# A change to a kernel

A Trainium2 kernel in Tile for eight cores. Each change is traced through the code before it is run; then its result is given, and at the end why.

## The inputs

From the reference program:

~~~python
kernel_name = 'mk_adaln_d1_jaxref_r8_2129ae'
~~~

The reference program's inputs, by name, type and shape, before any split over the cores:

~~~text
L0_attn_x: bfloat16 [32, 256, 128]
L0_attn_conv_w: bfloat16 [4, 1, 128]
L0_attn_conv_b: bfloat16 [128]
L0_attn_Wp: bfloat16 [128, 128]
L0_attn_bp: bfloat16 [128]
L0_attn_Ws: bfloat16 [128, 64]
L0_attn_bs: bfloat16 [64]
L0_attn_A_log: bfloat16 [64]
L0_attn_dt_log: bfloat16 [64]
L0_attn_Wo: bfloat16 [64, 128]
L0_attn_bo: bfloat16 [128]
L0_ffn_Wr: bfloat16 [128, 64]
L0_ffn_br: bfloat16 [64]
L0_ffn_Wup: bfloat16 [64, 128, 32]
L0_ffn_bup: bfloat16 [64, 32]
L0_ffn_Wgate: bfloat16 [64, 128, 32]
L0_ffn_bgate: bfloat16 [64, 32]
L0_ffn_Wdown: bfloat16 [64, 32, 128]
L0_ffn_bdown: bfloat16 [64, 128]
L0_c: bfloat16 [32, 128]
L0_wmod: bfloat16 [128, 768]
~~~

## The kernel

This version passes the check below.

~~~python
from contextlib import ExitStack
import numpy as np
import concourse.bass as bass
from concourse import mybir
F32 = mybir.dt.float32
BF = mybir.dt.bfloat16
I32 = mybir.dt.int32
AF = mybir.ActivationFunctionType
OP = mybir.AluOpType
AX = mybir.AxisListType
ET = mybir.EngineType
GRID = [-2.2, -1.5, -0.8, -0.5, -0.2, -0.13, -0.075, -0.048,
        -0.015, 0.019, 0.063, 0.2, 0.3, 0.46, 1.0, 1.9]
K = len(GRID)
KV, KP = 9, 1
GROUPS = [list(range(8))]
VIA_ACT = (1, 3, 5, 7, 9, 11, 13)
LNEXP = "natural_log_exp_and_others"
SILU = "silu_and_others"
def input_shard_spec():
    eight = ("core_a", "core_b", "hbm")
    return {"L0_attn_x": (eight, None, None), "L0_c": (eight, None)}
def kernel(tc, ins, outs):
    nc = tc.nc
    V, S, G, T = nc.vector, nc.scalar, nc.gpsimd, nc.tensor
    out = outs[0]
    x = ins["L0_attn_x"]
    with tc.sbuf_pool(name="w", bufs=1) as wp, tc.sbuf_pool(name="rot", bufs=3) as rot, \
            ExitStack() as stack, tc.tile_pool(name="dr", bufs=1, space=bass.MemoryType.DRAM) as dr, \
            tc.manual_schedule(engines={ET.PE, ET.Activation, ET.DVE, ET.Pool, ET.SP}):
        def sb(name, shape, dt=F32):
            return wp.tile(shape, dt, name=name)
        psa = tc.psum_pool(name="psa", bufs=1)
        pools = [psa.__enter__()]
        def bank(name, n=512, dt=F32, tag="a", bufs=7):
            return pools[0].tile([128, n], dt, name=name, tag=tag, bufs=bufs)
        def big(name):
            return pools[1].tile([128, 2, 512], F32, name=name, tag="big", bufs=2)
        def one(name):
            return pools[1].tile([128, 512], F32, name=name, tag="one", bufs=2)
        def small(name, n=512, dt=F32):
            return pools[1].tile([128, n], dt, name=name, tag="sm", bufs=2) if len(pools) > 1 else bank(name, n, dt)
        def row(name):
            return ins[name].rearrange("(o n) -> o n", o=1)
        class Gather:
            def __init__(self, dst):
                self.dst = dst
                self.ctx = tc.collective(replica_groups=GROUPS, shared_outs=[dst], sems=1)
                self.cc = self.ctx.__enter__()
                self.n = 0
            def send(self, dst, src):
                self.cc.remote_dma_broadcast_einops(dst, src, remote_sem=self.cc.sems[0], repeat="R p f -> S p R f")
                self.n += 16
            def wait(self):
                self.cc.wait_inc(self.cc.sems[0], self.n, acquire=[self.dst])
                self.ctx.__exit__(None, None, None)
        S.preload_act_table_set(LNEXP)
        y, a, g = nc.sync, nc.scalar, nc.gpsimd
        rowsA = sb("rowsA", [16, 128], BF)
        V.memset(rowsA[:], 0.0)
        epst = sb("epst", [128, 1])
        V.memset(epst[:], 1e-5)
        xs = sb("xs", [128, 4, 2, 128], BF)
        rowsB = sb("rowsB", [32, 128], BF)
        rowsC = sb("rowsC", [4, 128], BF)
        wmod = sb("wmod", [128, 768], BF)
        wpj = sb("wpj", [128, 2, 64], BF)
        ws = sb("ws", [128, 64], BF)
        wo2 = sb("wo2", [128, 128], BF)
        wr = sb("wr", [128, 64], BF)
        br1 = sb("br1", [1, 64], BF)
        bob = sb("bob", [1, 128], BF)
        bdn = sb("bdn", [128, 128], BF)
        wup = sb("wup", [128, 16, 4, 32], BF)
        wgt = sb("wgt", [128, 16, 4, 32], BF)
        wdn = sb("wdn", [128, 16, 128], BF)
        a.dma_start(out=rowsC[:], in_=ins["L0_c"][:, :])
        for half, eng in ((0, y), (1, a)):
            eng.dma_start(out=xs[:, 2 * half:2 * half + 2].rearrange("p b j d -> p b (j d)"),
                          in_=x[2 * half:2 * half + 2].rearrange("b (p j) d -> p b (j d)", j=2))
        y.dma_start(out=wmod[:], in_=ins["L0_wmod"][:, :])
        y.dma_start(out=rowsA[0:4, :], in_=ins["L0_attn_conv_w"].rearrange("k o d -> (k o) d"))
        a.dma_start(out=rowsA[4:5, :], in_=row("L0_attn_conv_b"))
        y.dma_start(out=rowsA[5:7, 0:64], in_=ins["L0_attn_bp"].rearrange("(c n) -> c n", c=2))
        a.dma_start(out=rowsA[7:8, 0:64], in_=row("L0_attn_bs"))
        y.dma_start(out=rowsA[8:9, 0:64], in_=row("L0_attn_A_log"))
        a.dma_start(out=rowsA[9:10, 0:64], in_=row("L0_attn_dt_log"))
        y.dma_start(out=wpj[:], in_=ins["L0_attn_Wp"].rearrange("d (c n) -> d c n", c=2))
        y.dma_start(out=ws[:], in_=ins["L0_attn_Ws"][:, :])
        y.dma_start(out=wo2[0:64, :], in_=ins["L0_attn_Wo"][:, :])
        y.dma_start(out=wo2[64:128, :], in_=ins["L0_attn_Wo"][:, :])
        y.dma_start(out=bob[:], in_=row("L0_attn_bo"))
        y.dma_start(out=br1[:], in_=row("L0_ffn_br"))
        y.dma_start(out=wr[:], in_=ins["L0_ffn_Wr"][:, :])
        y.dma_start(out=rowsB[0:16, :].rearrange("g (e h) -> g e h", e=4), in_=ins["L0_ffn_bup"].rearrange("(e g) h -> g e h", e=4))
        y.dma_start(out=rowsB[16:32, :].rearrange("g (e h) -> g e h", e=4), in_=ins["L0_ffn_bgate"].rearrange("(e g) h -> g e h", e=4))
        for e in range(4):
            sl = slice(e * 16, e * 16 + 16)
            y.dma_start(out=wup[:, :, e, :], in_=ins["L0_ffn_Wup"][sl].rearrange("g d h -> d g h"))
            y.dma_start(out=wgt[:, :, e, :], in_=ins["L0_ffn_Wgate"][sl].rearrange("g d h -> d g h"))
        for e in range(4):
            y.dma_start(out=wdn[e * 32:e * 32 + 32], in_=ins["L0_ffn_Wdown"][e * 16:e * 16 + 16].rearrange("g h d -> h g d"))
        for h in range(2):
            y.dma_start(out=bdn[h * 64:h * 64 + 64, :], in_=ins["L0_ffn_bdown"][:, :])
        iot = sb("iot", [128, 128], I32)
        G.iota(iot[:], [[1, 128]], base=128, channel_multiplier=-1)
        ones1 = sb("ones1", [1, 512], BF)
        G.memset(ones1[:], 1.0)
        warm = sb("warm", [128, 512], BF)
        G.memset(warm[:], 0.0)
        hT = sb("hT", [128, 4, 260], BF)
        G.memset(hT[:, :, 0:3], 0.0)
        addc = sb("addc", [128, 24])
        G.memset(addc[:], 0.0)
        G.memset(addc[:, 4:8], 1.0)
        G.memset(addc[:, 12:16], 1.0)
        onesf = sb("onesf", [128, 128])
        G.memset(onesf[:], 1.0)
        identb = sb("identb", [128, 128], BF)
        V.tensor_scalar(identb[:], iot[:], 128.0, None, OP.is_equal)
        m64 = sb("m64", [128, 128], I32)
        V.tensor_single_scalar(m64[:], iot[:], 63, OP.bitwise_and)
        hsum = sb("hsum", [128, 128], F32)
        V.tensor_scalar(hsum[:], m64[:], 0.0, None, OP.is_equal)
        identf = sb("identf", [128, 128], F32)
        V.tensor_scalar(identf[:], iot[:], 128.0, None, OP.is_equal)
        def ln_stats(mv, st, src):
            for i in range(4):
                V.bn_stats(st[:, i, :], src(i))
            for i in range(4):
                V.bn_aggr(mv[:, i, :], st[:, i, :])
        def ln_rs(rs, mv):
            S.activation(rs[:], mv[:, :, 1], AF.Ln, bias=epst[:, 0:1])
            S.activation(rs[:], rs[:], AF.Exp, scale=-0.5)
        def ln_nm(nm, mv, rs):
            V.scalar_tensor_tensor(nm[:], mv[:, :, 0], -1.0, rs[:], OP.mult, OP.mult)
        L = {}
        for n in ("a0", "a1", "b0", "b1"):
            L[n] = (sb("mv" + n, [128, 4, 2]), sb("st" + n, [128, 4, 6]), sb("rs" + n, [128, 4]), sb("nm" + n, [128, 4]))
        wps = bank("wps", tag="heat", bufs=1)
        def heat(n):
            for i in range(n):
                T.matmul(wps[:], lhsT=warm[:, 0:128], rhs=warm[:], start=True, stop=True)
        def bn(mv, st, src):
            for i in range(4):
                V.bn_stats(st[:, i, :], src(i))
        def aggr(mv, st):
            for i in range(4):
                V.bn_aggr(mv[:, i, :], st[:, i, :])
        def srcx(half):
            return lambda i: xs[:, 2 * half + i // 2, i % 2, :]
        (mv0, st0, rs0, nm0), (mv1, st1, rs1, nm1) = L["a0"], L["a1"]
        heat(5)
        cpc = small("cpc", 4, BF)
        T.transpose(cpc[:, 0:4], rowsC[:], identb[0:4, 0:4])
        bn(mv0, st0, srcx(0))
        cT = sb("cT", [128, 4])
        V.tensor_copy(cT[:], cpc[:, 0:4])
        sil = sb("sil", [128, 4])
        S.activation(sil[:], cT[:], AF.Exp, scale=-1.0)
        aggr(mv0, st0)
        ln_rs(rs0, mv0)
        V.tensor_scalar(sil[:], sil[:], 1.0, None, OP.add)
        V.bn_stats(st1[:, 0, :], srcx(1)(0))
        V.reciprocal(sil[:], sil[:])
        V.bn_stats(st1[:, 1, :], srcx(1)(1))
        V.tensor_tensor(sil[:], sil[:], cT[:], OP.mult)
        V.bn_stats(st1[:, 2, :], srcx(1)(2))
        V.bn_stats(st1[:, 3, :], srcx(1)(3))
        aggr(mv1, st1)
        ln_rs(rs1, mv1)
        wmf = sb("wmf", [128, 768])
        G.tensor_copy(wmf[:, 0:256], wmod[:, 0:256])
        S.copy(wmf[:, 256:512], wmod[:, 256:512])
        G.tensor_copy(wmf[:, 512:768], wmod[:, 512:768])
        mps = small("mps", 8)
        mps2 = small("mps2", 16)
        order = (0, 1, 3, 4, 2, 5)
        def modmm(js):
            for j in js:
                q = order[j]
                T.matmul((mps if j < 2 else mps2)[:, 4 * (j if j < 2 else j - 2):4 * (j if j < 2 else j - 2) + 4], lhsT=wmf[:, q * 128:(q + 1) * 128], rhs=sil[:], start=True, stop=True)
        heat(6)
        modmm((0, 1))
        heat(4)
        modc = sb("modc", [128, 24])
        ln_nm(nm0, mv0, rs0)
        xh = sb("xh", [128, 8, 128], BF)
        ptA = [bank(f"ptA{i}", 512, BF) for i in range(2)]
        def norm(eng, dst, src, rs, nm, i):
            if eng is S:
                S.activation(dst, src, AF.Identity, scale=rs[:, i:i + 1], bias=nm[:, i:i + 1])
            else:
                eng.tensor_scalar(dst, src, rs[:, i:i + 1], nm[:, i:i + 1], OP.mult, OP.add)
        for half in range(2):
            mv, st, rs, nm = L[f"a{half}"]
            if half:
                ln_nm(nm1, mv1, rs1)
            for i in range(4):
                s = 4 * half + i
                norm((V, S, V, G)[i], xh[:, s, :], xs[:, s // 2, s % 2, :], rs, nm, i)
        V.tensor_tensor(modc[:, 0:8], mps[:, 0:8], addc[:, 0:8], OP.add)
        cpa = small("cpa", 16, BF)
        T.transpose(cpa[:, 0:16], rowsA[:], identb[0:16, 0:16])
        for half in range(2):
            for i in range(4):
                b = 2 * half + i // 2
                T.transpose(ptA[b % 2][:, (b // 2) * 256 + (i % 2) * 128:(b // 2) * 256 + (i % 2) * 128 + 128],
                            xh[:, 4 * half + i, :], identb[:])
        heat(3)
        cols = sb("cols", [128, 16])
        V.tensor_copy(cols[:], cpa[:, 0:16])
        wpk = sb("wpk", [128, 4, 2, 64], BF)
        cbcol = sb("cbcol", [128, 1], BF)
        for k in (0, 1):
            G.tensor_scalar(wpk[:, k], wpj[:], cols[:, k:k + 1], 0.0, OP.mult, OP.add)
        for b in range(4):
            src = ptA[b % 2][:, (b // 2) * 256:(b // 2) * 256 + 256].rearrange("d (j p) -> d p j", j=2)
            dst = hT[:, b, 3:259].rearrange("d (p j) -> d p j", j=2)
            if b % 2 == 0:
                S.activation(dst, src, AF.Identity, scale=modc[:, 4 + b:5 + b], bias=modc[:, b:b + 1])
            else:
                V.tensor_scalar(dst, src, modc[:, 4 + b:5 + b], modc[:, b:b + 1], OP.mult, OP.add)
            if b == 1:
                for k in (2, 3):
                    V.tensor_scalar(wpk[:, k], wpj[:], cols[:, k:k + 1], None, OP.mult)
                V.tensor_copy(cbcol[:], cols[:, 4:5])
        S.preload_act_table_set("softplus")
        pB = [small("pB"), small("pC")]
        pU = small("pU")
        def proj(dst, w, k0, kn):
            for half in range(2):
                for k in range(kn):
                    T.matmul(dst[half * 64:half * 64 + 64], lhsT=w(k),
                             rhs=hT[:, 2 * half:2 * half + 2, k0 + k:k0 + k + 256],
                             start=(k == 0), stop=(k == kn - 1))
        bps = small("bps", 7)
        T.matmul(bps[:, 0:5], lhsT=hsum[:], rhs=cols[:, 5:10], start=True, stop=True)
        for c in range(2):
            for half in range(2):
                T.matmul(bps[half * 64:half * 64 + 64, 5 + c:6 + c], lhsT=wpj[:, c, :], rhs=cbcol[:], start=True, stop=True)
        proj(pB[0][:], lambda k: wpk[:, k, 0, :], 0, 4)
        modmm((4, 5, 2, 3))
        proj(pU[:], lambda k: ws[:], 3, 1)
        proj(pB[1][:], lambda k: wpk[:, k, 1, :], 0, 4)
        vec = sb("vec", [128, 7])
        V.tensor_copy(vec[:], bps[:, 0:7])
        bcv = sb("bcv", [128, 2])
        V.tensor_tensor(bcv[:], vec[:, 5:7], vec[:, 0:2], OP.add)
        spl = sb("spl", [128, 2])
        S.activation(spl[:], vec[:, 3:5], AF.Softplus)
        dec = sb("dec", [128, 1])
        V.tensor_tensor(dec[:], spl[:, 0:1], spl[:, 1:2], OP.mult)
        V.tensor_scalar(dec[:], dec[:], -1.0, 1.0, OP.mult, OP.add)
        d0 = rot.tile([128, 512], F32, name="d0", tag="tA", bufs=4)
        V.tensor_scalar(d0[:], warm[:], dec[:, 0:1], None, OP.add)
        V.memset(d0[:, 256:257], 0.0)
        V.tensor_tensor(modc[:, 8:24], mps2[:, 0:16], addc[:, 8:24], OP.add)
        gcl = sb("gcl", [128, 8])
        gtm = sb("gtm", [128, 8])
        V.tensor_scalar(gtm[:], modc[:, 16:24], 0.0, 2.0, OP.is_ge, OP.mult)
        V.scalar_tensor_tensor(gcl[:], modc[:, 16:24], -1.0, modc[:, 16:24], OP.mult, OP.max)
        V.tensor_scalar(gcl[:], gcl[:], 0.25, None, OP.max)
        V.scalar_tensor_tensor(gcl[:], gtm[:], -1.0, gcl[:], OP.add, OP.mult)
        dg = sb("dg", [128, 4, 128])
        for b in range(4):
            (G if b < 2 else V).tensor_scalar(dg[:, b, :], identf[:], gcl[:, b:b + 1], 0.0, OP.mult, OP.add)
        gps = small("gps")
        for b in range(4):
            T.matmul(gps[:, b * 128:(b + 1) * 128], lhsT=onesf[:], rhs=dg[:, b, :], start=True, stop=True)
        spB = rot.tile([128, 512], F32, name="spB", tag="tA", bufs=4)
        S.activation(spB[:], pB[0][:], AF.Softplus, bias=bcv[:, 0:1])
        gab = sb("gab", [128, 512])
        S.preload_act_table_set(SILU)
        S.copy(gab[:], gps[:])
        d1 = rot.tile([128, 512], F32, name="d1", tag="tA", bufs=4)
        V.scalar_tensor_tensor(d1[:], pU[:], vec[:, 2:3], spB[:], OP.add, OP.mult)
        stt = rot.tile([128, 512], F32, name="stt", tag="tA", bufs=4)
        V.tensor_tensor_scan(stt[:], d0[:], d1[:], 0.0, OP.mult, OP.add)
        thC = rot.tile([128, 512], F32, name="thC", tag="tA", bufs=4)
        S.activation(thC[:], pB[1][:], AF.Tanh, bias=bcv[:, 1:2])
        S.preload_act_table_set(LNEXP)
        wob = sb("wob", [128, 2, 128], BF)
        for half in range(2):
            hs = slice(half * 64, half * 64 + 64)
            V.scalar_tensor_tensor(wob[hs], wo2[hs, :].unsqueeze(1).to_broadcast([64, 2, 128]), spl[hs, 1:2],
                                   gab[hs, half * 256:half * 256 + 256].rearrange("p (b d) -> p b d", b=2),
                                   OP.mult, OP.mult)
        gbo = sb("gbo", [1, 4, 128], BF)
        G.tensor_tensor(gbo[:], gab[0:1, :].rearrange("p (b d) -> p b d", b=4),
                        bob[:].unsqueeze(1).to_broadcast([1, 4, 128]), OP.mult)
        yT = sb("yT", [128, 512], BF)
        V.tensor_tensor(yT[:], stt[:], thC[:], OP.mult)
        cpb = small("cpb", 32, BF)
        T.transpose(cpb[:, 0:32], rowsB[:], identb[0:32, 0:32])
        bug = sb("bug", [128, 32])
        heat(8)
        pidx = sb("pidx", [128, 1], I32)
        G.iota(pidx[:], [[0, 1]], base=0, channel_multiplier=1)
        jcol = sb("jcol", [128, 1])
        G.tensor_scalar(jcol[:], pidx[:], 64.0, 1.0, OP.is_ge, OP.mult)
        sgn = sb("sgn", [128, 1])
        G.tensor_scalar(sgn[:], jcol[:], 2.0, -1.0, OP.mult, OP.add)
        dcol = sb("dcol", [128, 128])
        G.tensor_scalar(dcol[:], hsum[:], sgn[:, 0:1], 0.0, OP.mult, OP.add)
        eye2 = sb("eye2", [128, 64])
        G.tensor_copy(eye2[:], hsum[:, 0:64])
        hcol = sb("hcol", [128, 2], BF)
        G.memset(hcol[:, 0:1], 1.0)
        G.memset(hcol[:, 1:2], -0.5)
        c256 = sb("c256", [1, 16], BF)
        G.memset(c256[:], 256.0)
        gf = sb("gf", [128, K])
        for i in range(K):
            G.memset(gf[:, i:i + 1], float(np.exp(GRID[i])) / 8.0)
        grid = sb("grid", [128, K + 2])
        G.memset(grid[:, 0:1], 0.0)
        G.memset(grid[:, K + 1:K + 2], 1.0)
        cd = sb("cd", [128, 2 * K + 3])
        G.memset(cd[:, 0:1], 4096.0)
        G.memset(cd[:, K + 1:K + 2], 0.0)
        V.tensor_copy(bug[:], cpb[:, 0:32])
        iota32 = sb("iota32", [128, 32])
        G.iota(iota32[:], [[1, 32]], base=1, channel_multiplier=0, allow_small_or_imprecise_dtypes=True)
        ones64 = sb("ones64", [128, 1], BF)
        G.memset(ones64[:], 1.0)
        pa = [small(f"pa{i}") for i in range(2)]
        x2 = sb("x2", [128, 2, 512])
        for half in range(2):
            hs = slice(half * 64, half * 64 + 64)
            for i in range(4):
                s = 4 * half + i
                b, j = s // 2, s % 2
                o = pa[half][:, i * 128:(i + 1) * 128]
                lhs = yT[hs, (b % 2) * 256:(b % 2) * 256 + 256].rearrange("n (p j) -> n j p", j=2)[:, j, :]
                T.matmul(o, lhsT=ones1[:, 0:128], rhs=gbo[:, b, :], start=True, stop=False)
                T.matmul(o, lhsT=lhs, rhs=wob[hs, b % 2, :], start=False, stop=True)
        xh2 = sb("xh2", [128, 8, 128], BF)
        h2T = sb("h2T", [128, 8, 128], BF)
        ptB, lg = {}, {}
        esb = sb("esb", [128, 4, 2, 64])
        psm = sb("psm", [128, 4, 2, 64])
        mx = sb("mx", [128, 2, 4])
        sme = sb("sme", [128, 2, 4])
        def resid(half):
            V.tensor_tensor(x2[:, half, :], pa[half][:], xs[:, 2 * half:2 * half + 2].rearrange("p b j d -> p (b j d)"), OP.add)
        def src2(half):
            return lambda i: x2[:, half, i * 128:(i + 1) * 128]
        def norm2(half):
            mv, st, rs, nm = L[f"b{half}"]
            ln_nm(nm, mv, rs)
            for bb in range(2):
                ptB[half, bb] = small(f"ptB{half}{bb}", 256, BF)
            for i in range(4):
                s = 4 * half + i
                norm((V, S, G, V)[i], xh2[:, s, :], src2(half)(i), rs, nm, i)
                T.transpose(ptB[half, i // 2][:, (i % 2) * 128:(i % 2) * 128 + 128], xh2[:, s, :], identb[:])
        def mod2(half, bb):
            b = 2 * half + bb
            dst = h2T[:, 2 * b:2 * b + 2, :].rearrange("d j p -> d (j p)")
            src = ptB[half, bb][:]
            if bb == 1:
                S.activation(dst, src, AF.Identity, scale=modc[:, 12 + b:13 + b], bias=modc[:, 8 + b:9 + b])
            else:
                V.tensor_scalar(dst, src, modc[:, 12 + b:13 + b], modc[:, 8 + b:9 + b], OP.mult, OP.add)
        def logits(half):
            lg[half] = small(f"lg{half}", 256)
            for i in range(4):
                s = 4 * half + i
                o = lg[half][:, i * 64:(i + 1) * 64]
                T.matmul(o, lhsT=ones1[:, 0:128], rhs=br1[:], start=True, stop=False)
                T.matmul(o, lhsT=h2T[:, s, :], rhs=wr[:], start=False, stop=True)
        def maxes(half):
            V.tensor_reduce(mx[:, half], lg[half][:].rearrange("p (k e) -> p k e", k=4), AX.X, OP.max)
            V.tensor_scalar(mx[:, half], mx[:, half], -1.0, None, OP.mult)
        def exps(half):
            for i in range(4):
                S.activation(esb[:, i, half, :], lg[half][:, i * 64:(i + 1) * 64], AF.Exp, bias=mx[:, half, i:i + 1],
                             accum_out=sme[:, half, i:i + 1])
        def softmax(half):
            V.reciprocal(sme[:, half], sme[:, half])
            V.tensor_tensor(psm[:, :, half, :], esb[:, :, half, :],
                            sme[:, half].unsqueeze(2).to_broadcast([128, 4, 64]), OP.mult)
        hh = sb("hh", [128, 16, 1024], BF)
        sua = [None] * 16
        h2f = h2T[:].rearrange("d s p -> d (s p)")
        acts = []
        for i in range(16):
            acts.append(("s", i))
            if i >= 2 and (i - 1) in VIA_ACT:
                acts.append(("p", i - 1))
        if 15 in VIA_ACT:
            acts.append(("p", 15))
        dves = [(i, t) for i in range(16) if i not in VIA_ACT for t in range(2)]
        apend, vpend, gts = [], [], {}
        def a_mm():
            k, i = acts.pop(0)
            w = wup if k == "s" else wgt
            p = big(f"pa{k}{i}")
            for t in range(2):
                T.matmul(p[:, t], lhsT=w[:, i].rearrange("d e h -> d (e h)"), rhs=h2f[:, t * 512:(t + 1) * 512],
                         start=True, stop=True)
            apend.append((k, i, p[:].rearrange("p t n -> p (t n)")))
        def a_ev():
            k, i, p = apend.pop(0)
            if k == "s":
                sua[i] = rot.tile([128, 1024], BF, name=f"su{i}", tag="su", bufs=10)
                S.activation(sua[i][:], p, AF.Silu, bias=bug[:, i:i + 1])
            else:
                gts[i] = rot.tile([128, 1024], BF, name="gt", bufs=4)
                S.activation(gts[i][:], p, AF.Identity, bias=bug[:, 16 + i:17 + i])
            return k, i
        def p_mul(eng, i):
            eng.tensor_tensor(hh[:, i, :], gts[i][:], sua[i][:], OP.mult)
        def v_mm():
            i, t = dves.pop(0)
            p = one(f"pv{i}{t}")
            T.matmul(p[:], lhsT=wgt[:, i].rearrange("d e h -> d (e h)"), rhs=h2f[:, t * 512:(t + 1) * 512],
                     start=True, stop=True)
            vpend.append((i, t, p))
        def v_ev():
            i, t, p = vpend.pop(0)
            sl = slice(t * 512, t * 512 + 512)
            V.scalar_tensor_tensor(hh[:, i, sl], p[:], bug[:, 16 + i:17 + i], sua[i][:, sl], OP.add, OP.mult)
        def ffn(steps):
            for c in steps.replace(" ", ""):
                if c == "a":
                    a_mm()
                elif c == "v":
                    v_mm()
                elif c == "V":
                    v_ev()
                else:
                    k, i = a_ev()
                    if k == "p":
                        p_mul(G, i)
        ev1 = sb("ev1", [128, 8, 1])
        ex1 = Gather(ev1[:])
        (mv0, st0, rs0, nm0), (mv1, st1, rs1, nm1) = L["b0"], L["b1"]
        resid(0)
        bn(mv0, st0, src2(0))
        aggr(mv0, st0)
        ln_rs(rs0, mv0)
        resid(1)
        heat(5)
        norm2(0)
        bn(mv1, st1, src2(1))
        mod2(0, 1)
        mod2(0, 0)
        aggr(mv1, st1)
        ln_rs(rs1, mv1)
        logits(0)
        heat(3)
        norm2(1)
        maxes(0)
        exps(0)
        mod2(1, 0)
        mod2(1, 1)
        logits(1)
        softmax(0)
        m8 = sb("m8", [128, 2, 8])
        pz = sb("pz", [128, 64])
        V.max(m8[:, 0, :], psm[:, 0, 0, :])
        V.match_replace(pz[:], m8[:, 0, :], psm[:, 0, 0, :], -1.0)
        maxes(1)
        exps(1)
        V.max(m8[:, 1, :], pz[:])
        q1 = small("q1", 1)
        T.matmul(q1[:], lhsT=onesf[:], rhs=m8[:, 1, 7:8], start=True, stop=True)
        vl = sb("vl", [128, 1])
        V.tensor_scalar(vl[:], q1[:], 1.0 / 128.0, None, OP.mult)
        ex1.send(ev1[:], vl[:])
        ex1.wait()
        S.preload_act_table_set(SILU)
        softmax(1)
        psa.__exit__(None, None, None)
        pools.append(stack.enter_context(tc.psum_pool(name="psb", bufs=2, reuse_waits="tile")))
        vb = sb("vb", [128, 1])
        V.tensor_reduce(vb[:], ev1[:].rearrange("p r f -> p (r f)"), AX.X, OP.add)
        V.tensor_scalar(grid[:, 1:K + 1], gf[:], vb[:, 0:1], 0.9999999, OP.mult, OP.min)
        ev2 = sb("ev2", [128, 8, K])
        ex2 = Gather(ev2[:])
        ffn("aavv")
        cl = small("cl")
        src = psm[:].rearrange("p k h e -> p (k h e)")
        kinds = [V] * KV + [G] * KP + [S] * (K - KV - KP)
        for i in sorted(range(K), key=lambda i: (0.4 * i if kinds[i] is V else 1.4 * (i - KV + 1) if kinds[i] is G else 0.62 * (i - KV - KP + 1))):
            eng = kinds[i]
            mk = rot.tile([128, 4, 128], BF, name="mk" + ("S" if eng is S else "V"), tag="mk" + ("S" if eng is S else "V"), bufs=6)
            dst = mk[:].rearrange("p k m -> p (k m)")
            if eng is S:
                S.activation(dst, src, AF.Sign, bias=grid[:, i + 1:i + 2], scale=-1.0)
            else:
                eng.tensor_scalar(dst, src, grid[:, i + 1:i + 2], 1.0, OP.is_ge, OP.mult)
            T.matmul(cl[:, 256:512], lhsT=warm[:, 0:128], rhs=warm[:, 0:256], start=True, stop=True)
            for k in range(4):
                T.matmul(cl[:, i:i + 1], lhsT=mk[:, k, :], rhs=hcol[:, 1:2] if eng is S else hcol[:, 0:1],
                         start=(k == 0), stop=(k == 3 and eng is not S))
            if eng is S:
                T.matmul(cl[:, i:i + 1], lhsT=ones1[:, 0:128], rhs=c256[:, 0:1], start=False, stop=True)
        cls = sb("cls", [128, K])
        V.tensor_copy(cls[:], cl[:, 0:K])
        ex2.send(ev2[:], cls[:])
        ex2.wait()
        pp = small("pp", 512)
        for k in range(4):
            T.transpose(pp[:, k * 128:(k + 1) * 128], psm[:, k].rearrange("p h e -> p (h e)"), identf[:])
        ffn("AaAa")
        P = sb("P", [128, 512])
        ptot = sb("ptot", [128, 1])
        V.tensor_scalar(P[:], pp[:], 1.0, None, OP.mult, OP.add, accum_out=ptot[:])
        N1 = K + 1
        dvg = sb("dvg", [128, N1])
        V.tensor_tensor(dvg[:], grid[:, 1:N1 + 1], grid[:, 0:N1], OP.subtract)
        ffn("VvVv")
        csx = cd[:, 0:K + 2]
        V.tensor_reduce(csx[:, 1:K + 1], ev2[:].rearrange("p r f -> p f r"), AX.X, OP.add)
        V.scalar_tensor_tensor(cd[:, K + 2:2 * K + 3], csx[:, 0:N1], 2.0 ** -11, csx[:, 1:N1 + 1], OP.add, OP.subtract)
        q3 = small("q3", 4 * N1 + 2)
        T.matmul(q3[:, 0:2 * N1 + 1], lhsT=onesf[:], rhs=cd[:], start=True, stop=True)
        T.matmul(q3[:, 2 * N1 + 1:4 * N1 + 2], lhsT=hsum[:], rhs=cd[:], start=True, stop=True)
        ctv, dct = q3[:, 0:N1], q3[:, N1 + 1:2 * N1 + 1]
        cev, dce = q3[:, 2 * N1 + 1:3 * N1 + 1], q3[:, 3 * N1 + 2:4 * N1 + 2]
        ev3 = sb("ev3", [128, 8, 2, 10])
        ex3 = Gather(ev3[:])
        ffn("AaAaAa")
        rct = sb("rct", [128, N1])
        V.reciprocal(rct[:], dct)
        ft = sb("ft", [128, N1])
        V.scalar_tensor_tensor(ft[:], ctv, -131072.0, rct[:], OP.add, OP.mult)
        rce = sb("rce", [128, N1])
        V.reciprocal(rce[:], dce)
        V.tensor_scalar(ft[:], ft[:], 0.0, 1.0, OP.max, OP.min)
        cv = sb("cv", [128, 1])
        V.scalar_tensor_tensor(ft[:], ft[:], 1.0, dce, OP.mult, OP.mult, accum_out=cv[:])
        k0 = sb("k0", [128, 1])
        V.tensor_scalar(k0[:], cv[:], -1.0 / 64.0, 127.5 + 8388608.0, OP.mult, OP.add)
        V.tensor_scalar(k0[:], k0[:], 8388608.0, 64.0, OP.subtract, OP.mult)
        ca = sb("ca", [128, N1])
        V.tensor_scalar(ca[:], cev, k0[:, 0:1], None, OP.subtract)
        fu = sb("fu", [128, 2, N1])
        V.scalar_tensor_tensor(fu[:, 0, :], ca[:], 16.0, rce[:], OP.add, OP.mult)
        V.scalar_tensor_tensor(fu[:, 1, :], ca[:], -48.0, rce[:], OP.add, OP.mult)
        V.tensor_scalar(fu[:], fu[:], 0.0, 1.0, OP.max, OP.min)
        u2 = sb("u2", [128, 2])
        for j in range(2):
            V.scalar_tensor_tensor(fu[:, j, :], fu[:, j, :], 1.0, dvg[:], OP.mult, OP.mult, accum_out=u2[:, j:j + 1])
        q5 = small("q5", 1)
        T.matmul(q5[:], lhsT=onesf[:], rhs=k0[:], start=True, stop=True)
        ls = sb("ls", [128, 2, 10])
        for j in range(2):
            mk = rot.tile([128, 512], F32, name="mk", bufs=2)
            V.scalar_tensor_tensor(mk[:], P[:], u2[:, j:j + 1], P[:], OP.is_lt, OP.mult, accum_out=ls[:, j, 9:10])
            V.max(ls[:, j, 0:8], mk[:])
            scr = rot.tile([128, 512], BF, name="scrA", bufs=2)
            S.activation(scr[:], P[:], AF.Sign, bias=u2[:, j:j + 1], scale=-1.0, accum_out=ls[:, j, 8:9])
            V.tensor_tensor(ls[:, j, 9:10], ptot[:], ls[:, j, 9:10], OP.subtract)
        for j in range(2):
            for h in range(2):
                ex3.send(ev3[j * 64:j * 64 + 64, :, h, :], ls[h * 64:h * 64 + 64, j, :])
        ex3.wait()
        sumF = sb("sumF", [128, 1])
        V.tensor_scalar(sumF[:], q5[:], 1.0 / 128.0, None, OP.mult)
        kj = sb("kj", [128, 1])
        V.scalar_tensor_tensor(kj[:], jcol[:], 64.0, k0[:], OP.mult, OP.add)
        ffn("AaVvVvAaAa")
        ev3f = ev3[:].rearrange("p r h f -> p (r h) f")
        srt = sb("srt", [128, 32])
        cand = sb("cand", [128, 16, 8])
        V.max(srt[:, 0:8], ev3f[:, :, 0:8])
        V.match_replace(cand[:], srt[:, 0:8], ev3f[:, :, 0:8], -1.0)
        agg = sb("agg", [128, 2])
        V.tensor_reduce(agg[:], ev3f[:, :, 8:10].rearrange("p a f -> p f a"), AX.X, OP.add)
        V.max(srt[:, 8:16], cand[:])
        cu = sb("cu", [128, 1])
        V.tensor_scalar(cu[:], agg[:, 0:1], -0.5, 4096.0, OP.mult, OP.add)
        V.match_replace(cand[:], srt[:, 8:16], cand[:], -1.0)
        rr = sb("rr", [128, 1])
        V.tensor_tensor(rr[:], kj[:], cu[:], OP.subtract)
        spre = agg[:, 1:2]
        V.max(srt[:, 16:24], cand[:])
        V.tensor_scalar(rr[:], rr[:], 0.0, 32.0, OP.max, OP.min)
        dpre = sb("dpre", [128, 64])
        V.tensor_scalar(dpre[:], dcol[:, 0:64], spre, None, OP.mult)
        V.match_replace(cand[:], srt[:, 16:24], cand[:], -1.0)
        rz = sb("rz", [128, 1])
        V.tensor_scalar(rz[:], rr[:], 0.5, 2.0, OP.is_lt, OP.mult)
        V.max(srt[:, 24:32], cand[:])
        junk = sb("junk", [128, 32])
        sl32 = sb("sl32", [128, 1])
        V.scalar_tensor_tensor(junk[:], iota32[:], rr[:, 0:1], srt[:], OP.is_le, OP.mult, accum_out=sl32[:])
        junk2 = sb("junk2", [128, 32])
        tht = sb("tht", [128, 1])
        V.scalar_tensor_tensor(junk2[:], iota32[:], rr[:, 0:1], srt[:], OP.is_equal, OP.mult, accum_out=tht[:])
        sd = sb("sd", [128, 64])
        V.scalar_tensor_tensor(sd[:], dcol[:, 0:64], sl32[:, 0:1], dpre[:], OP.mult, OP.add)
        q6 = small("q6", 64)
        T.matmul(q6[:], lhsT=onesf[:], rhs=sd[:], start=True, stop=True)
        V.scalar_tensor_tensor(tht[:], tht[:], 1.0 - 2.0 ** -22, rz[:], OP.mult, OP.add)
        th2 = sb("th2", [128, 2])
        V.tensor_tensor(th2[:, 1:2], tht[:], jcol[:], OP.mult)
        V.tensor_tensor(th2[:, 0:1], tht[:], th2[:, 1:2], OP.subtract)
        q7 = small("q7", 2)
        T.matmul(q7[:], lhsT=hsum[:], rhs=th2[:], start=True, stop=True)
        ffn("Aa")
        gj = sb("gj", [128, 64])
        ng = sb("ng", [128, 1])
        gcol = sb("gcol", [128, 1])
        V.scalar_tensor_tensor(gj[:], q6[:], 1.0, eye2[:], OP.mult, OP.mult, accum_out=gcol[:])
        V.tensor_scalar(gj[:], q6[:], gcol[:, 0:1], None, OP.is_gt, OP.add, accum_out=ng[:])
        tq = sb("tq", [128, 2])
        V.tensor_copy(tq[:], q7[:, 0:2])
        V.tensor_tensor(tq[:, 1:2], tq[:, 1:2], tq[:, 0:1], OP.subtract)
        se = sb("se", [128, 1])
        V.tensor_scalar(se[:], ng[:], sumF[:, 0:1], 2048.0, OP.add, OP.is_lt)
        th = sb("th", [128, 1])
        V.scalar_tensor_tensor(th[:], se[:], tq[:, 1:2], tq[:, 0:1], OP.mult, OP.add)
        fsT = sb("fsT", [128, 512], BF)
        V.scalar_tensor_tensor(fsT[:], P[:], th[:, 0:1], P[:], OP.is_ge, OP.mult)
        fsd = dr.tile([128, 512], BF, name="fsd")
        fxa = sb("fxa", [128, 2, 16, 512], BF)
        y.dma_start(out=fsd[:], in_=fsT[:])
        for h in range(2):
            for q in range(4):
                sl = slice(4 * q, 4 * q + 4)
                y.dma_start(out=fxa[:, h, sl, :],
                            in_=fsd[h * 64:h * 64 + 64].rearrange("(e g) t -> e g t", e=4)[:, sl].rearrange("e g t -> e (g t)")
                            .unsqueeze(1).to_broadcast([4, 32, 2048]))
        rinv = sb("rinv", [128, 8])
        full = sb("full", [128, 2, 8, 512], BF)
        accs = {}
        ov = out.rearrange("(r b) (p j) d -> p r b (j d)", b=4, j=2)
        hms = {}
        def hm(h, q, eng):
            hms[h, q] = rot.tile([128, 2, 512], BF, name="hm", bufs=5)
            eng.tensor_tensor(hms[h, q][:], hh[:, 2 * q:2 * q + 2, h * 512:(h + 1) * 512], fxa[:, h, 2 * q:2 * q + 2, :], OP.mult)
        started, left = {}, {0: 8, 1: 8}
        def down(h, q):
            hs = slice(h * 64, h * 64 + 64)
            if h not in started:
                started[h] = True
                accs[h] = small(f"acc{h}")
                T.matmul(accs[h][:], lhsT=bdn[hs, :], rhs=fsT[hs, :], start=True, stop=False)
            left[h] -= 1
            for t in range(2):
                T.matmul(accs[h][:], lhsT=wdn[:, 2 * q + t, :], rhs=hms[h, q][:, t], start=False, stop=(left[h] == 0 and t == 1))
        def rows(h):
            hs = slice(h * 64, h * 64 + 64)
            rsp = pools[1].tile([128, 4], F32, name=f"rsp{h}", tag="sm", bufs=2)
            for k in range(4):
                T.matmul(rsp[:, k:k + 1], lhsT=fsT[hs, k * 128:k * 128 + 128], rhs=ones64[hs, :], start=True, stop=True)
            V.tensor_scalar(rinv[:, 4 * h:4 * h + 4], rsp[:, 0:4], 1e-6, None, OP.add)
        def finish(h):
            acc = accs[h]
            yb = sb(f"yb{h}", [128, 512], BF)
            for bb in range(2):
                b = 2 * h + bb
                S.activation(yb[:, bb * 256:bb * 256 + 256], acc[:, bb * 256:bb * 256 + 256], AF.Identity, scale=gcl[:, 4 + b:5 + b])
            pt = pools[1].tile([128, 512], BF, name=f"pt{h}", tag="one", bufs=2)
            ob = sb(f"ob{h}", [128, 512], BF)
            for k in range(4):
                ks = slice(k * 128, (k + 1) * 128)
                T.transpose(pt[:, ks], yb[:, ks], identb[:])
            for k in range(4):
                ks = slice(k * 128, (k + 1) * 128)
                V.scalar_tensor_tensor(ob[:, ks], pt[:, ks], rinv[:, 4 * h + k:4 * h + k + 1], x2[:, h, ks], OP.mult, OP.add)
            exo = Gather(full[:, h])
            exo.send(full[:, h], ob[:])
            exo.wait()
            for bb in range(2):
                (y, a)[bb].dma_start(out=ov[:, :, 2 * h + bb], in_=full[:, h, :, bb * 256:bb * 256 + 256])
        rows(0)
        rows(1)
        V.reciprocal(rinv[:], rinv[:])
        DA, DV, DH, DP, DPE, LAT = 1.0, 0.67, 0.61, 2.08, 0.23, 0.2
        now = {"A": 0.0, "V": 0.5, "G": 0.0, "T": 0.0}
        afill, vfill = [0.0] * len(apend), [0.0] * len(vpend)
        aslot, vslot = [0.0] * (2 - len(apend)), [0.0] * (2 - len(vpend))
        sdone, gdone, gtt, hdone = {}, {}, {}, {}
        for i in range(16):
            if sua[i] is not None:
                sdone[i] = 0.0
        pendS = {i for k, i in acts if k == "s"} | {i for k, i, p in apend if k == "s"}
        pendV = [(i, t) for i, t, p in vpend] + list(dves)
        pendP = [i for k, i, p in apend if k == "p"] + [i for k, i in acts if k == "p"]
        for i in range(16):
            if i not in pendP and not any(i == v for v, t in pendV):
                gdone[i] = 0.0
        for i, t, p in vpend:
            if t == 1:
                gdone[(i, 0)] = 0.0
        hleft = [(h, q) for h in range(2) for q in range(8)]
        dleft = list(hleft)
        fxt = {(h, c): 5.5 + 1.6 * (4 * h + c + 1) for h in range(2) for c in range(4)}
        def gready(q):
            r = [gdone.get(2 * q), gdone.get(2 * q + 1)]
            return None if None in r else max(r)
        fin0 = False
        while hleft or dleft or vpend or apend or acts or dves or gtt:
            cand = []
            if apend:
                cand.append((max(now["A"], afill[0] + LAT), 0, "A", None))
            if vpend and vpend[0][0] in sdone:
                cand.append((max(now["V"], vfill[0] + LAT, sdone[vpend[0][0]] + LAT), 0, "V", None))
            for i, t in gtt.items():
                if i in sdone:
                    cand.append((max(now["G"], t + LAT, sdone[i] + LAT), 0, "P", i))
                    break
            if acts and aslot:
                cand.append((max(now["T"], aslot[0] + LAT), 1, "a", None))
            if dves and vslot:
                cand.append((max(now["T"], vslot[0] + LAT), 0, "v", None))
            rd = [(max(gready(q) + LAT, fxt[h, q // 2]), h, q) for h, q in hleft if gready(q) is not None]
            if rd:
                t, h, q = min(rd, key=lambda r: (max(r[0], now["V"]), r[1], r[2]))
                cand.append((max(now["V"], t), 1, "H", (h, q, V)))
                if not gtt and len(hleft) > 5:
                    t, h, q = max(rd, key=lambda r: (-max(r[0], now["G"]), r[1], r[2]))
                    cand.append((max(now["G"], t), 2, "H", (h, q, G)))
            dd = [(hdone[x] + LAT, x) for x in dleft if x in hdone]
            if dd:
                t, x = min(dd)
                cand.append((max(now["T"], t), 2, "D", x))
            t, _, c, x = min(cand, key=lambda e: e[:2])
            if c == "A":
                k, i = a_ev()
                afill.pop(0)
                now["A"] = t + DA
                aslot.append(t + DA)
                if k == "s":
                    sdone[i] = t + DA
                else:
                    gtt[i] = t + DA
            elif c == "V":
                i, th_ = vpend[0][0], vpend[0][1]
                v_ev()
                vfill.pop(0)
                now["V"] = t + DV
                vslot.append(t + DV)
                if th_ == 1:
                    gdone[i] = t + DV
            elif c == "P":
                p_mul(G, x)
                del gtt[x]
                now["G"] = t + DP
                gdone[x] = t + DP
            elif c == "a":
                a_mm()
                aslot.pop(0)
                now["T"] = t + 2 * DPE
                afill.append(t + 2 * DPE)
            elif c == "v":
                v_mm()
                vslot.pop(0)
                now["T"] = t + DPE
                vfill.append(t + DPE)
            elif c == "H":
                h, q, eng = x
                hm(h, q, eng)
                hleft.remove((h, q))
                e, d = ("V", DH) if eng is V else ("G", DP)
                now[e] = t + d
                hdone[h, q] = t + d
            else:
                down(*x)
                dleft.remove(x)
                now["T"] = t + 2 * DPE
            if not fin0 and left[0] == 0 and (len(hleft) <= 2):
                finish(0)
                fin0 = True
        if not fin0:
            finish(0)
        finish(1)
~~~

## The check

Each version is built for the chip and then run in the instruction-level simulator with its race detector on. The run must end, and the outputs must be finite and agree with the reference within bounds. A version can fail by a data race, a semaphore race, a deadlock, NaN or inf, wrong values, a read of memory that it has not written, or a refusal by the build. The simulator fills memory that was never written with NaN and refuses most reads of bytes that still belong to an earlier tile. Tile gives a tile its slot at its first write; tiles of one tag take their slots in the order in which the code first writes them, while other ready work may be reordered; a deadlock over slots is found when the kernel is built.

## Change 1, to the kernel above

~~~diff
--- before.py
+++ after.py
@@ -2,6 +2,8 @@
 import numpy as np
 import concourse.bass as bass
 from concourse import mybir
+from concourse.libnrt import PhysicalAddress
+from concourse.replica_groups import get_dma_mask_from_physical, logical_to_physical_core_id
 F32 = mybir.dt.float32
 BF = mybir.dt.bfloat16
 I32 = mybir.dt.int32
@@ -627,7 +629,20 @@
                             in_=fsd[h * 64:h * 64 + 64].rearrange("(e g) t -> e g t", e=4)[:, sl].rearrange("e g t -> e (g t)")
                             .unsqueeze(1).to_broadcast([4, 32, 2048]))
         rinv = sb("rinv", [128, 8])
-        full = sb("full", [128, 2, 8, 512], BF)
+        full = sb("full", [128, 4, 8, 256], BF)
+        tail = tc.collective(replica_groups=GROUPS, shared_outs=[full[:]], sems=4)
+        tcc = tail.__enter__()
+        def phys(arm, rank):
+            return logical_to_physical_core_id(arm.logical - arm.logical % 8 + rank, arm.node_id_4)
+        def to_rank0(b, src):
+            for arm in tc.SwitchCoreId([ET.Pool]):
+                masks = [get_dma_mask_from_physical(phys(arm, r), phys(arm, 0)) for r in range(8)]
+                rank = arm.logical % 8
+                to = PhysicalAddress.from_phys(phys(arm, 0), node_id=arm.node_id_4)
+                tcc.remote_dma(full[:, b, rank], src, remote_sem=tcc.sems[b], pid=to.pnc, routing_id=to.rid,
+                               dma_engine_mask=masks[rank])
+                if rank == 0:
+                    tcc.wait_inc(tcc.sems[b], sum(bin(m).count("1") for m in masks), acquire=[full[:, b]])
         accs = {}
         ov = out.rearrange("(r b) (p j) d -> p r b (j d)", b=4, j=2)
         hms = {}
@@ -664,11 +679,10 @@
             for k in range(4):
                 ks = slice(k * 128, (k + 1) * 128)
                 V.scalar_tensor_tensor(ob[:, ks], pt[:, ks], rinv[:, 4 * h + k:4 * h + k + 1], x2[:, h, ks], OP.mult, OP.add)
-            exo = Gather(full[:, h])
-            exo.send(full[:, h], ob[:])
-            exo.wait()
             for bb in range(2):
-                (y, a)[bb].dma_start(out=ov[:, :, 2 * h + bb], in_=full[:, h, :, bb * 256:bb * 256 + 256])
+                to_rank0(2 * h + bb, ob[:, bb * 256:bb * 256 + 256])
+            for bb in range(2):
+                y.dma_start(out=ov[:, :, 2 * h + bb], in_=full[:, 2 * h + bb])
         rows(0)
         rows(1)
         V.reciprocal(rinv[:], rinv[:])
@@ -771,3 +785,4 @@
         if not fin0:
             finish(0)
         finish(1)
+        tail.__exit__(None, None, None)
~~~

### Trace

1. Hunks in order.
 - Two imports: `PhysicalAddress`, and the mask and core-id helpers.
 - `full` goes from `[128, 2, 8, 512]` to `[128, 4, 8, 256]` BF, the same 16384 bytes per partition. One collective `tail` is opened over it with `sems=4`. `phys` and `to_rank0` are defined.
 - In `finish`, the `Gather` `exo` with its send and wait goes. Two `to_rank0` calls and two output DMAs on `y` replace it, where the DMAs used `y` and `a` before.
 - `tail.__exit__` comes after `finish(1)`. No PSUM tag or bank changes.

2. Shapes. `ob` is `[128, 512]`, and `ob[:, bb * 256:bb * 256 + 256]` is `[128, 256]`. `full[:, b, rank]` is `[128, 256]`, and for b=0, rank 0 it starts at element 0. Middle: b=2, rank 3 starts at (2·8+3)·256 = 4864. Last: b=3, rank 7 starts at 7936 and ends at 8192, which is the row's end. The output side `ov[:, :, 2 * h + bb]` is `[128, 8, 256]` and `full[:, 2 * h + bb]` is `[128, 8, 256]`. For h=1, bb=0 the batch is b=2 on both sides, and `finish` scales columns `bb * 256` with `b = 2 * h + bb`. The layout is consistent and every index lies inside the tile.

3. Is anything still using the old layout of `full`? The only readers printed are the two new output DMAs. The `exo` wait was tied to `full[:, h]` and leaves together with its send, so no orphaned wait remains.

4. Semaphore counts. Each rank runs the arm matching its own id. `masks` holds the engine mask from each rank r to rank 0, and the sender uses `masks[rank]`. Rank 0 waits for `sum(bin(m).count("1") for m in masks)` on `tcc.sems[b]`. Both sides derive the physical ids from `arm.logical - arm.logical % 8 + rank`, so the mask that rank 5 sends with is the fifth term of rank 0's sum. If each engine in the mask posts one increment, the eight senders supply exactly what is awaited. The Trainium skill describes a DMA completion as one increment per participating engine plus a top-up to the full count. It does not say what a masked remote DMA posts. The passing `Gather` counts 16 for a broadcast in which each destination hears from eight senders, which fits two engines per sender and destination. The exact masks are not printed, so the count agrees only on that reading.

5. Can two batches meet each other's wait? `to_rank0` uses `tcc.sems[b]` with b = 0, 1 in `finish(0)` and b = 2, 3 in `finish(1)`. Each of the four semaphores is waited once, for all eight senders, so a partial count from one batch cannot release another.

6. Is there a cycle between ranks? On rank 0, Pool issues its own b=0 transfer and then waits. Ranks 1 to 7 issue b=0 and go straight on to b=1, because the wait sits under `if rank == 0`. Their `ob` comes from their local `fsT`, `hh` and `x2`, after the `ex3.wait()` that all ranks have already passed. While rank 0's Pool waits it delays its later `hm` products, but no other rank needs those. Self-delivery from rank 0 is issued before its wait. The printed lines show no deadlock. What `tail.__exit__` waits for is not printed.

7. Are the source bytes stable? `ob{h}` comes from `sb` with a distinct name per half in a one-buffer pool, and no later write to it is printed. The Pool transfer reads SBUF, not PSUM, so the operand is legal for that queue.

8. Who orders the output DMA on rank 0? The wait carries `acquire=[full[:, b]]`, and `y.dma_start(... in_=full[:, 2 * h + bb])` comes later in the code and reads exactly that slice. The acquire on Pool thus becomes the producer that the DMA on `y` depends on. For b=0 the read covers eight ranks × 256 columns, and all eight transfers are in the awaited sum. On rank 0 the data is present.

9. Who writes `full` on rank 1? Every destination is given by `to = PhysicalAddress.from_phys(phys(arm, 0), ...)` with `pid=to.pnc, routing_id=to.rid`, so all eight senders write rank 0's SBUF. On rank 1, `remote_dma(full[:, b, rank], src, ...)` names `full`, but the bytes land in rank 0's copy. No memset, copy or DMA into `full` appears in the printed lines, and the removed `exo.send` was the only former writer. So on ranks 1 to 7 all 8192 elements per partition of `full` are unwritten for the whole run.

10. Does anything read those bytes there? `for bb in range(2): y.dma_start(out=ov[:, :, 2 * h + bb], in_=full[:, 2 * h + bb])` stands outside `to_rank0` and outside any rank test. Rank 3, for example, runs it for b = 0, 1, 2, 3 and copies its own `full` into its own `out`. The `w` pool has one buffer and `full` has its own name, so the bytes are fresh rather than an earlier tile's. The simulator has filled them with NaN, and those ranks' outputs become NaN in all four batches. Before the change, `remote_dma_broadcast_einops` filled every rank's `full` before the same read.

11. Could this be harmless? It would be if the check took the result from rank 0 alone and let a DMA move unwritten bytes on other cores. `input_shard_spec` lists inputs only, and no printed line says which ranks' outputs are compared. The check demands finite outputs and names reads of unwritten memory as failures. Nothing printed exempts ranks 1 to 7.

12. Weighing. The layout, the per-batch semaphores and rank 0's acquire close. The mask count and the collective's exit rest on lines not shown. The one certain fact is that seven ranks export a `full` that nobody wrote, on every schedule. NaN in those outputs is the likeliest first report. An outright refusal of the unwritten read is a near alternative. A pass remains possible if only rank 0's output counts. The forecast is NaN, held with moderate confidence.

Verdict before the run: it produces NaN or inf (chance of passing: 40 in 100).

### Result

The version read memory that it had not written, or went out of bounds.

~~~text
concourse.bass_interp.WorkerFailure: Worker process crashed during simulation: 3 (exit code 1), 6 (exit code 1), 7 (exit code 1), 8 (exit code 1)
Worker 3 raised RuntimeError: Attempt to read data for sbuf tensor full_884 (id: 166) accessed memory that's uninitialized
(The other workers' errors are in this exception's `raised`, and on stderr.)
~~~

## Trying a fix

Steps 9 and 10 found this fault. The message's `full_884`, on worker 3, is the local `full` that the untested `y.dma_start` in `finish` reads, while every `remote_dma` lands in rank 0. Only rank 0 may run that read.

~~~diff
--- before.py
+++ after.py
@@ -682,6 +682,8 @@
             for bb in range(2):
                 to_rank0(2 * h + bb, ob[:, bb * 256:bb * 256 + 256])
-            for bb in range(2):
-                y.dma_start(out=ov[:, :, 2 * h + bb], in_=full[:, 2 * h + bb])
+            for arm in tc.SwitchCoreId([ET.SP]):
+                if arm.logical % 8 == 0:
+                    for bb in range(2):
+                        y.dma_start(out=ov[:, :, 2 * h + bb], in_=full[:, 2 * h + bb])
         rows(0)
         rows(1)
~~~

Only rank 0 now reads `full`, after the counts declared with `acquire=[full[:, b]]`, so the unwritten read disappears on ranks 1 to 7. No tile or semaphore is added. The new risks are a switch on `ET.SP` with empty arms, and a check that compares the `out` of the other ranks, which they no longer write. The mask counts are also not yet proven. A pass is somewhat more likely than not. Chance of passing: 62 in 100.

The patched version passed the check.

The pass confirms that only rank 0 needs the output read, and that a switch on `ET.SP` with empty arms builds; the patched version was not run on a chip. The patch cures the fault: each remaining read of `full` has its eight writers. It gives up the export by ranks 1 to 7, which the check evidently does not need, and keeps every push to rank 0. The mask counts stay as the change wrote them.

## Why change 1 failed

The rule comes from the check: most reads of an SBUF tile need an earlier write of those bytes as that same tile, by any core, in the memory that is read. A remote push to one other rank writes the receiver's copy and leaves the sender's own untouched. Before the change, the `Gather` broadcast filled every rank's `full`, so an output DMA that all ranks run was sound. What ranks 1 to 7 would export on a chip from unwritten bytes is not shown; the failing version was not run on one.

The trace in hindsight. The cause was reached, but the predicted form was wrong: the run refused the read instead of carrying NaN on. Steps 9 and 10 decided it.

Step 10's "those ranks' outputs become NaN in all four batches" is false: the read of `full` raised an error first. Step 6's "issues its own b=0 transfer and then waits" and "it delays its later `hm` products" are false: `wait_inc` by default executes nothing and holds no engine; this core's later accesses of `full[:, b]` wait. Its "because the wait sits under `if rank == 0`" falls with them: no rank's Pool is held by such a wait, inside the test or outside it. Step 8's "acquire on Pool" errs likewise; the output DMA itself waits.

Step 11's doubt closes one way: unwritten bytes are refused even in a DMA. Its other half is borne out too, since the patched version passes with ranks 1 to 7 exporting nothing. Step 4's mask count rested on unseen lines; the patched version keeps it and passes. Its "fifth term of rank 0's sum" is false: `masks` starts at rank 0, so `masks[5]` is the sixth term, though sender and sum still use the same mask. The patched version shows no second fault.

To carry over. When a broadcast becomes a push to one rank, check every read of the destination that still runs on all ranks, and name who writes those bytes on each core.
